# Node blocks of unequal width: a table of blocks with narrower ones at the end, and a faster schedule for the last node updates

A Trainium2 kernel in Tile, reviewed for correctness before it was run.

## The reference

~~~python
import numpy as np
import jax
import jax.numpy as jnp
def _softmax(x, axis=-1):
    return jax.nn.softmax(x, axis=axis)
def _gelu(x):
    return jax.nn.gelu(x, approximate=True)
def _silu(x):
    return jax.nn.silu(x)
def _sigmoid(x):
    return jax.nn.sigmoid(x)
def _layernorm(x, axis=-1, eps=1e-05):
    m = jnp.mean(x, axis=axis, keepdims=True)
    v = jnp.var(x, axis=axis, keepdims=True)
    return (x - m) / jnp.sqrt(v + eps)
def _scatter_add(tgt, idx, src, axis=0):
    return tgt.at[idx].add(src)
def _segment_sum(src, seg, n):
    return jax.ops.segment_sum(src, seg, n)
kernel_name = 'mk_gnn_preln_d1_gnn_r8_ce48a6'
def setup_inputs(seed: int=0):
    np.random.seed(seed)
    _w = jnp.asarray
    def _rec_inputs():
        import jax
        import jax.numpy as jnp
        _gk = jax.random.key(seed)
        x = -0.000202 + 1 * jax.random.normal(jax.random.fold_in(_gk, 1), (12500, 128), jnp.float32)
        src = jax.random.randint(jax.random.fold_in(_gk, 2), (400000,), 0, 12500, jnp.int32)
        dst = jax.random.randint(jax.random.fold_in(_gk, 3), (400000,), 0, 12500, jnp.int32)
        _o = jnp.argsort(dst, stable=True)
        src = src[_o]
        dst = dst[_o]
        edge_attr_32 = 0.000196303 + 1.00016 * jax.random.normal(jax.random.fold_in(_gk, 11), (400000, 32), jnp.float32)
        return (x, src, dst, edge_attr_32)
    x, src, dst, edge_attr_32 = _rec_inputs()
    def _L0_gnn_setup():
        import jax, jax.numpy as jnp
        import numpy as np
        N, E = (6250, 100000)
        ND, ED, OD = (128, 32, 128)
        key = jax.random.key(seed)
        ks = jax.random.split(key, 12)
        inp = {'x': jax.random.normal(ks[0], (N, ND), dtype=jnp.float32), 'ei': jax.random.randint(ks[1], (2, E), 0, N, dtype=jnp.int64), 'ea': jax.random.normal(ks[2], (E, ED), dtype=jnp.float32), 'w1': jax.random.normal(ks[3], (2 * ND + ED, OD), dtype=jnp.float32) / np.sqrt(2 * ND + ED), 'b1': jnp.zeros((OD,), dtype=jnp.float32), 'w2': jax.random.normal(ks[4], (OD, OD), dtype=jnp.float32) / np.sqrt(OD), 'b2': jnp.zeros((OD,), dtype=jnp.float32), 'w_ih': jax.random.normal(ks[5], (OD, 3 * ND), dtype=jnp.float32) / np.sqrt(OD), 'b_ih': jnp.zeros((3 * ND,), dtype=jnp.float32), 'w_hh': jax.random.normal(ks[6], (ND, 3 * ND), dtype=jnp.float32) / np.sqrt(ND), 'b_hh': jnp.zeros((3 * ND,), dtype=jnp.float32)}
        return inp
    _L0_gnn_all = _L0_gnn_setup()
    _L0_gnn_in = {k: v for k, v in _L0_gnn_all.items() if k in ('w1', 'b1', 'w2', 'b2', 'w_ih', 'b_ih', 'w_hh', 'b_hh')}
    del _L0_gnn_all
    return {'x': x, 'src': src, 'dst': dst, 'edge_attr_32': edge_attr_32, 'L0_gnn_w1': _L0_gnn_in['w1'], 'L0_gnn_b1': _L0_gnn_in['b1'], 'L0_gnn_w2': _L0_gnn_in['w2'], 'L0_gnn_b2': _L0_gnn_in['b2'], 'L0_gnn_w_ih': _L0_gnn_in['w_ih'], 'L0_gnn_b_ih': _L0_gnn_in['b_ih'], 'L0_gnn_w_hh': _L0_gnn_in['w_hh'], 'L0_gnn_b_hh': _L0_gnn_in['b_hh']}
def reference(x, src, dst, edge_attr_32, L0_gnn_w1, L0_gnn_b1, L0_gnn_w2, L0_gnn_b2, L0_gnn_w_ih, L0_gnn_b_ih, L0_gnn_w_hh, L0_gnn_b_hh):
    import jax
    import jax.numpy as jnp
    def _L0_gnn_ref(x, ei, ea, w1, b1, w2, b2, w_ih, b_ih, w_hh, b_hh):
        import jax, jax.numpy as jnp
        import numpy as np
        N, E = (6250, 100000)
        ND, ED, OD = (128, 32, 128)
        s, d = (ei[0], ei[1])
        h = jnp.concatenate([x[s], x[d], ea], axis=-1)
        m = jax.nn.relu(h @ w1 + b1) @ w2 + b2
        agg = jax.ops.segment_sum(m, d, num_segments=x.shape[0])
        gi = agg @ w_ih + b_ih
        gh = x @ w_hh + b_hh
        i_r, i_z, i_n = jnp.split(gi, 3, axis=-1)
        h_r, h_z, h_n = jnp.split(gh, 3, axis=-1)
        r = jax.nn.sigmoid(i_r + h_r)
        z = jax.nn.sigmoid(i_z + h_z)
        n = jnp.tanh(i_n + r * h_n)
        return (1.0 - z) * n + z * x
    edge_index = jnp.stack([src, dst])
    h = jnp.maximum(_layernorm(x, axis=-1), 0.0)
    x = x + _L0_gnn_ref(h, edge_index, edge_attr_32, L0_gnn_w1, L0_gnn_b1, L0_gnn_w2, L0_gnn_b2, L0_gnn_w_ih, L0_gnn_b_ih, L0_gnn_w_hh, L0_gnn_b_hh)
    return x
_drawn_inputs = setup_inputs
def setup_inputs(seed=0):
    import zlib
    import numpy as np
    out = dict(_drawn_inputs(seed))
    spreads = {'L0_gnn_b1': (0.0, 0.1),
     'L0_gnn_b2': (0.0, 0.1),
     'L0_gnn_b_ih': (0.0, 0.766),
     'L0_gnn_b_hh': (0.0, 0.8)}
    factors = {}
    for name, (base, spread) in spreads.items():
        noise = np.random.default_rng([zlib.crc32(name.encode()), seed]).standard_normal(out[name].shape)
        drawn = base * np.exp(spread * noise) if base else spread * noise
        out[name] = jnp.asarray(drawn.astype(out[name].dtype))
    for name, factor in factors.items():
        out[name] = (out[name] * factor).astype(out[name].dtype)
    return out
~~~

## The kernel before

This version passed the check below.

Parts that the change does not touch are left out, as marked.

~~~python
from contextlib import ExitStack
import concourse.bass as bass
import concourse.tile as tile
from concourse import mybir
from concourse._compat import with_exitstack
from concourse.masks import make_identity
F32 = mybir.dt.float32
F16 = mybir.dt.float16
I32 = mybir.dt.int32
U8 = mybir.dt.uint8
U16 = mybir.dt.uint16
BF16 = mybir.dt.bfloat16
ET = mybir.EngineType
AF = mybir.ActivationFunctionType
ALU = mybir.AluOpType
AX = mybir.AxisListType
N, E, D, DE = 12500, 400000, 128, 32
T = E // 128
GRP = 4
PAIR = 2 * GRP
SUP0 = T % PAIR
NP = T // PAIR + 1
NU = 2 * NP
V = 32
SHIFT = 8
LAST = N - V - SHIFT
BP, BW = 14, 512
NB = -(-NP // BP)
DMIN = 320
QP = 2
W = 96
NT = -(-N // 128)
NFULL = N // 128
BAT = (4,) + (8,) * 11 + (NFULL - 92, 1)
RAW = 10
GBUFS = 7
EARLY = 4
PLACE = 20
CH = PLACE * PAIR
LOAD = 32
PIECE = 4 * LOAD
STEP = {"act": 4, "dve": 8}
SPREAD = {"dve": 24, "act": 19}
NR = 12672
H_AT = 16512
@with_exitstack
def tile_gnn(ctx: ExitStack, tc: tile.TileContext, x, src, srcT, dstT, dstP, eaT, eaP, w1, b1, w2T, b2,
# ... lines 48 to 50 left out
    const = ctx.enter_context(tc.tile_pool(name="const", bufs=1))
    hT_all = const.tile([128, N], F32, name="hT_all")
    h_bytes = hT_all.bitcast(U8)
    gp = ctx.enter_context(tc.tile_pool(name="gp", bufs=GBUFS))
    p2 = ctx.enter_context(tc.tile_pool(name="p2", bufs=2))
    p3i = ctx.enter_context(tc.tile_pool(name="p3i", bufs=3))
    early = ExitStack()
    ge = early.enter_context(tc.tile_pool(name="ge", bufs=EARLY, side="right"))
    ps2 = ctx.enter_context(tc.tile_pool(name="ps2", bufs=2, space=bass.MemoryType.PSUM))
    ps1 = ctx.enter_context(tc.tile_pool(name="ps1", bufs=1, space=bass.MemoryType.PSUM))
    dram = ctx.enter_context(tc.tile_pool(name="dram", bufs=1, space=bass.MemoryType.DRAM))
    def tiles(k):
        return (0 if k == 0 else SUP0 + (k - 1) * PAIR, SUP0 + k * PAIR)
    def unit_tiles(u):
        k, h = divmod(u, 2)
# ... lines 66 to 70 left out
    for m, n in SPREAD.items():
        lo, hi = {"dve": (JOBS0 + 3, NP - 9), "act": (JOBS0 + 11, NP - 6)}[m]
        for i in range(n):
# ... lines 74 to 76 left out
            mode[k] = m
            order[m].append(k)
    src_i = {}
    def indices(c):
        if c * CH < T:
            n = min(CH, T - c * CH)
            src_i[c] = p3i.tile([128, CH], I32, name="src_i")
            nc.sync.dma_start(src_i[c][:, :n], srcT[:, c * CH:c * CH + n])
    indices(0)
    NPL = -(-NP // PLACE)
    dst_i = {}
    def dst_tile(c):
        if c >= NPL:
            return
        t0, t1 = tiles(c * PLACE)[0], tiles(min(NP, (c + 1) * PLACE) - 1)[1]
        dst_i[c] = p3i.tile([128, CH], I32, name="dst_i", bufs=2)
        nc.sync.dma_start(dst_i[c][:, :t1 - t0], dstT[:, t0:t1])
    ident = const.tile([128, 128], F32, name="ident")
    make_identity(nc, ident)
    iota = const.tile([128, V], F16, name="iota")
    nc.gpsimd.iota(iota, pattern=[[1, V]], base=0, channel_multiplier=0,
                   allow_small_or_imprecise_dtypes=True)
    A = dram.tile([N, D], F32, name="A")
    stats = dram.tile([N, 2], F32, name="stats")
    S = dram.tile([NR, D + 1], F32, name="S")
    G = {}
# ... lines 103 to 111 left out
    def gather(k):
# ... lines 113 to 115 left out
        G[k] = pool.tile([128, GRP, 2, D], F32, name="G")
# ... lines 117 to 125 left out
    RB = [const.tile([128, GRP, D + 4], F32, name=f"RB{i}") for i in range(3)]
    for r in RB:
        nc.vector.memset(r[:, :, D:], 1.0)
    OHB = [const.tile([128, GRP, 2, V], F32, name=f"OH{i}") for i in range(6)]
    nc.vector.memset(OHB[0], 0.0)
    w1a = const.tile([128, D], F32, name="w1a")
    nc.scalar.dma_start(w1a, w1[0:128, :])
    eps = const.tile([128, 1], F32, name="eps")
    nc.vector.memset(eps, 1e-5)
    ones = const.tile([1, 128], F32, name="ones")
    nc.vector.memset(ones, 1.0)
    brow = const.tile([33, 512], F32, name="brow")
    nc.vector.memset(brow, 0.0)
    zrow = const.tile([1, BW], BF16, name="zrow")
    nc.vector.memset(zrow, 0.0)
    RW = [const.tile([128, 2, D], F32, name=f"RW{i}") for i in range(4)]
# ... lines 142 to 144 left out
    def bn(pool, xs, P, n):
        b = pool.tile([128, 8, 6], F32, name="bn")
        mv = pool.tile([128, 8, 2], F32, name="mv")
# ... lines 148 to 152 left out
    def bn_sqrt(pool, mv, P, n):
        s = pool.tile([128, 8], F32, name="s")
        nc.scalar.activation(s[:P, :n], mv[:P, :n, 1], AF.Sqrt, bias=eps[:P, :])
        return mv, s
    def bn_fin(pool, st, mvs, P, n):
        mv, s = mvs
        y = pool.tile([128, 8], F32, name="y")
        nc.vector.reciprocal(y[:P, :n], s[:P, :n])
        v = pool.tile([128, 8], F32, name="v")
# ... lines 162 to 170 left out
    st_all = const.tile([128, NT, 2], F32, name="st_all")
    nc.vector.memset(st_all[:, NFULL, :], 0.0)
    with tc.tile_pool(name="pp", bufs=3) as pp:
# ... lines 174 to 183 left out
        def load(b):
            if b < len(bats):
                i0, n = bats[b]
                P = PB(b)
                xs[b] = pp.tile([128, 8, D], F32, name="xs", bufs=5)
# ... lines 189 to 203 left out
        w1b = const.tile([128, D], F32, name="w1b")
        nc.sync.dma_start(w1b, w1[128:256, :])
        wih_s = const.tile([128, 3 * D], F32, name="wih_s")
        nc.sync.dma_start(wih_s, wih)
        whh_s = const.tile([128, 3 * D], F32, name="whh_s")
        nc.sync.dma_start(whh_s, whh)
        w2T_s = const.tile([128, D], F32, name="w2T_s")
        nc.sync.dma_start(w2T_s, w2T)
        b2_s = const.tile([128, 1], F32, name="b2_s")
        nc.sync.dma_start(b2_s, b2.rearrange("(f o) -> f o", o=1))
        rows = const.tile([1, 6 * D + D], F32, name="rows")
# ... lines 215 to 221 left out
        base_d = const.tile([1, NP - 1], I32, name="base_d")
# ... lines 223 to 235 left out
        NC = len(chunks)
        for q in range(NC + 3):
# ... lines 238 to 242 left out
            if 1 <= q <= NC:
                b, i0, c, e, P, n0 = chunk(q - 1)
                pts[q - 1] = ps2.tile([128, 512], F32, name="oh")
# ... lines 246 to 250 left out
            if q >= 3:
                b, i0, c, e, P, n0 = chunk(q - 3)
                if c == 0:
                    asb[b] = pp.tile([128, 8, D], F32, name="asb", bufs=2)
                copy = nc.scalar.copy if q % 4 == 2 else nc.vector.tensor_copy
                copy(asb[b][:P, c:e, :], pas.pop(q - 3)[:P, :e - c, :])
            if q < NC:
# ... lines 258 to 262 left out
            if 1 <= q <= NC:
                b, i0, c, e, P, n0 = chunk(q - 1)
                copy = nc.scalar.copy if q % 4 == 0 else nc.vector.tensor_copy
                copy(columns(b, c, e), pts.pop(q - 1)[:, :(e - c) * P].rearrange(
                    "f (i p) -> f i p", i=e - c))
            if q >= 3:
                b, i0, c, e, P, n0 = chunk(q - 3)
                if e == bats[b][1]:
                    nc.sync.dma_start(nodes(A, i0, e, P), asb[b][:P, :e, :])
            if 2 <= q <= NC + 1:
                b, i0, c, e, P, n0 = chunk(q - 2)
                pas[q - 2] = ps2.tile([128, GRP, D], F32, name="pre")
                for j in range(c, e):
                    nc.tensor.matmul(pas[q - 2][:P, j - c, :], columns(b, j, j + 1)[:, 0, :],
                                     w1a, start=True, stop=True)
        for b0, b1, n in ((0, 1, BAT[0]), (1, 12, 8), (12, 13, BAT[12])):
            i0 = sum(BAT[:b0])
            for b in range(b0, b1):
                i = i0 + (b - b0) * n
                nc.sync.dma_start(
                    stats[i * 128:(i + n) * 128, :].rearrange("(p i) o -> p (i o)", i=n),
                    st_all[:, i:i + n, :].rearrange("p i o -> p (i o)"))
        nc.sync.dma_start(stats[NFULL * 128:N, :], st_all[:N - NFULL * 128, NFULL, :])
    p3 = ctx.enter_context(tc.tile_pool(name="p3", bufs=3, reuse_waits="tile"))
    TOT = p3.tile([128, 2 * BW - DMIN], F32, name="TOT", bufs=1)
    DEG = p3.tile([33, 2 * BW - DMIN], F32, name="DEG", bufs=1)
    nc.vector.memset(TOT, 0.0)
    nc.vector.memset(DEG, 0.0)
    nc.vector.memset(DEG[32:33, :BW], 1.0)
    dcol = p3.tile([128, NP + 128], F16, name="dcol", bufs=1)
    nc.vector.memset(dcol, 0.0)
    sums = p3.tile([2 * V, BP, D], F32, name="sums", bufs=1)
    base_f = const.tile([1, NP], F32, name="base_f")
    nc.vector.tensor_copy(base_f[:, 1:], base_d)
    nc.vector.memset(base_f[:, 0:1], 0.0)
    nc.vector.tensor_scalar(base_f, base_f, float(LAST), 0.0, op0=ALU.min, op1=ALU.max)
    base_b = p3.tile([128, NP, 2], F32, name="base_b", bufs=1)
    pm = ps1.tile([128, 512], F32, name="misc")
    nc.tensor.matmul(pm[:, :NP], ones, base_f, start=True, stop=True)
    nc.vector.tensor_copy(base_b[:, :, 0], pm[:, :NP])
    nc.vector.tensor_scalar(base_b[:, :, 1], pm[:, :NP], float(SHIFT), None, op0=ALU.add)
    place_c = const.tile([2 * V, 1], F32, name="place_c")
    nc.gpsimd.iota(place_c, pattern=[[0, 1]], base=0, channel_multiplier=1,
                   allow_small_or_imprecise_dtypes=True)
    node_of = p3.tile([2 * V, NP], F32, name="node_of", bufs=1)
    for a in range(2):
        s = slice(V * a, V * (a + 1))
        nc.vector.tensor_scalar(node_of[s, :], base_b[s, :, a], place_c[s, :], float(-V * a),
                                op0=ALU.add, op1=ALU.add)
    blk_f = const.tile([1, NB], F32, name="blk_f")
    nc.vector.tensor_scalar(blk_f, base_f[:, ::BP], float(N - BW), None, op0=ALU.min)
    blk_i = const.tile([1, NB], I32, name="blk_i")
    nc.vector.tensor_copy(blk_i, blk_f)
    off_f = const.tile([1, NB, 16], F32, name="off_f")
    off_i = const.tile([1, NB, 16], I32, name="off_i")
    base_i = const.tile([1, NB, 16], I32, name="base_i")
    step_f = const.tile([1, NB], F32, name="step_f")
    step_i = const.tile([1, NB], I32, name="step_i")
    nc.vector.memset(off_f, 0.0)
    for k0, k1, b0, b1_, n in ((0, (NB - 1) * BP, 0, NB - 1, BP),
                               ((NB - 1) * BP, NP, NB - 1, NB, NP - (NB - 1) * BP)):
        nc.vector.tensor_tensor(
            off_f[:, b0:b1_, :n], base_f[:, k0:k1].rearrange("o (b n) -> o b n", n=n),
            blk_f[:, b0:b1_, None].to_broadcast([1, b1_ - b0, n]), op=ALU.subtract)
        nc.vector.tensor_copy(base_i[:, b0:b1_, :n],
                              base_f[:, k0:k1].rearrange("o (b n) -> o b n", n=n))
    nc.vector.tensor_scalar(off_i, off_f, float(BW - V - SHIFT), 0.0, op0=ALU.min, op1=ALU.max)
    nc.vector.tensor_tensor(step_f[:, 1:], blk_f[:, 1:], blk_f[:, :-1], op=ALU.subtract)
    nc.vector.memset(step_f[:, 0:1], float(BW))
    step_c = const.tile([1, NB], F32, name="step_c")
    nc.vector.tensor_scalar(step_c, step_f, float(BW), float(DMIN), op0=ALU.min, op1=ALU.max)
    nc.vector.tensor_copy(step_i, step_c)
    nc.vector.tensor_tensor(step_f, step_f, step_c, op=ALU.not_equal)
    dloc = const.tile([128, T], F16, name="dloc")
    lim = const.tile([128, 2, NPL], F32, name="lim")
    def place(c):
        if c >= NPL:
            return
        k0, k1 = c * PLACE, min(NP, (c + 1) * PLACE)
        t0, t1 = tiles(k0)[0], tiles(k1 - 1)[1]
        df = p2.tile([128, CH], F32, name="dst_f")
        nc.vector.tensor_copy(df[:, :t1 - t0], dst_i.pop(c)[:, :t1 - t0])
        if k0 == 0:
            for a in range(2):
                e = min(SUP0, (a + 1) * GRP)
                nc.vector.tensor_scalar(dloc[:, a * GRP:e], df[:, a * GRP:e],
                                        float(-SHIFT * a), None, op0=ALU.add)
        kb = max(k0, 1)
        tb = tiles(kb)[0]
        nc.vector.tensor_tensor(
            dloc[:, tb:t1].rearrange("p (k t) -> p k t", t=GRP),
            df[:, tb - t0:t1 - t0].rearrange("p (k t) -> p k t", t=GRP),
            base_b[:, kb:k1, :].rearrange("p k a -> p (k a)")[:, :, None].to_broadcast(
                [128, 2 * (k1 - kb), GRP]), op=ALU.subtract)
        nc.vector.tensor_reduce(lim[:, 0, c:c + 1], dloc[:, t0:t1], AX.X, ALU.max)
        nc.vector.tensor_reduce(lim[:, 1, c:c + 1], dloc[:, t0:t1], AX.X, ALU.min)
    place(0)
    dst_tile(1)
    b1b = const.tile([128, D], F32, name="b1b")
    pm = ps1.tile([128, 512], F32, name="nd")
    nc.tensor.matmul(pm[:, :D], ones, rows[:, 768:896], start=True, stop=True)
    nc.vector.tensor_copy(b1b, pm[:, :D])
    w2ih = const.tile([128, 3 * D], F32, name="w2ih")
    def node_setup():
        pm = ps1.tile([128, 512], F32, name="nd")
        nc.tensor.matmul(pm[:, :384], w2T_s, wih_s, start=True, stop=True)
        nc.vector.tensor_copy(w2ih, pm[:, :384])
        pm = ps1.tile([128, 512], F32, name="misc")
        nc.tensor.matmul(pm[0:1, :384], b2_s, wih_s, start=True, stop=True)
        nc.vector.tensor_copy(brow[0:1, :384], pm[0:1, :384])
        nc.vector.tensor_tensor(rows[:, 0:256], rows[:, 0:256], rows[:, 384:640], op=ALU.add)
        nc.vector.tensor_copy(brow[32:33, 0:384], rows[:, 0:384])
        nc.vector.tensor_copy(brow[32:33, 384:512], rows[:, 640:768])
    spot = const.tile([2 * V, V + SHIFT], F32, name="spot")
    spot_h = const.tile([128, V + SHIFT], F16, name="spot_h")
    nc.vector.memset(spot, 0.0)
    nc.vector.memset(spot_h, 0.0)
    nc.vector.tensor_copy(spot[0:V, 0:V], ident[0:V, 0:V])
    nc.vector.tensor_copy(spot[V:2 * V, SHIFT:SHIFT + V], ident[V:2 * V, V:2 * V])
    nc.vector.tensor_copy(spot_h[:2 * V, :], spot)
    flag = const.tile([1, 1], I32, name="flag")
    def check_windows():
        m = const.tile([128, 2], F32, name="lim1")
        nc.vector.tensor_reduce(m[:, 0:1], lim[:, 0, :], AX.X, ALU.max)
        nc.vector.tensor_reduce(m[:, 1:2], lim[:, 1, :], AX.X, ALU.min)
        bad = const.tile([128, 2], F32, name="bad")
        nc.vector.tensor_scalar(bad[:, 0:1], m[:, 0:1], float(V - 1), None, op0=ALU.is_gt)
        nc.vector.tensor_scalar(bad[:, 1:2], m[:, 1:2], 0.0, None, op0=ALU.is_lt)
        one = const.tile([128, 1], F32, name="one")
        nc.vector.tensor_tensor(one, bad[:, 0:1], bad[:, 1:2], op=ALU.max)
        pm = ps2.tile([128, 512], F32, name="oh")
        nc.tensor.transpose(pm[0:1, :128], one, ident)
        f = const.tile([1, 8], F32, name="flags")
        nc.vector.tensor_reduce(f[:, 0:1], pm[0:1, :128], AX.X, ALU.max)
        nc.vector.tensor_reduce(f[:, 6:7], off_f, AX.XY, ALU.max)
        nc.vector.tensor_reduce(f[:, 7:8], off_f, AX.XY, ALU.min)
        nc.vector.tensor_scalar(f[:, 1:2], f[:, 6:7], float(BW - V - SHIFT), None, op0=ALU.is_gt)
        nc.vector.tensor_scalar(f[:, 5:6], f[:, 7:8], 0.0, None, op0=ALU.is_lt)
        nc.vector.tensor_reduce(f[:, 2:3], step_f, AX.X, ALU.max)
        nc.vector.tensor_scalar(f[:, 3:4], blk_f[:, NB - 1:NB], float(N - BW), None,
                                op0=ALU.not_equal)
        nc.vector.tensor_copy(f[:, 4:5], f[:, 5:6])
        nc.vector.tensor_reduce(f[:, 6:7], f[:, 0:6], AX.X, ALU.max)
        nc.vector.tensor_copy(flag, f[:, 6:7])
    Ls, Ds, OH, RT, HE, SEG = ({} for _ in range(6))
    hand = {}
    def fetch(q):
        if q * QP >= NP:
            return
        n = min(QP, NP - q * QP)
        Ls[q] = p3.tile([128, QP * 512], F32, name="L")
        c = slice(q * QP * 512, (q * QP + n) * 512)
        nc.sync.dma_start(Ls[q][2 * V:, :n * 512], eaP[:, c])
    def fetch_d(q):
        if q * QP >= NP:
            return
        n = min(QP, NP - q * QP)
        c = slice(q * QP * 512, (q * QP + n) * 512)
        Ds[q] = p3.tile([2 * V, QP * 512], I32, name="Ld")
        for a in range(2):
            nc.sync.dma_start(Ds[q][V * a:V * (a + 1), :n * 512],
                              dstP[a:a + 1, c].to_broadcast([V, n * 512]))
    def onehot_T(k):
        if k >= NP:
            return
        c = slice((k % QP) * 512, (k % QP + 1) * 512)
        nc.vector.tensor_scalar(Ls[k // QP][:2 * V, c], Ds[k // QP][:, c], node_of[:, k:k + 1],
                                None, op0=ALU.is_equal)
    bases, PB_, HW = {}, {}, {}
    def window_copy(k):
        if k >= NP:
            return
        b = k // BP
        if k % BP == 0:
            n = min(BP, NP - k)
            _, vals = nc.values_load_multi_w_load_instructions(
                base_i[0:1, b, 0:n], engines=[ET.DVE], min_val=0, max_val=LAST,
                skip_runtime_bounds_check_because="clamped above")
            for i, v in enumerate(vals):
                bases[k + i] = v
        HW[k] = p3.tile([128, 2, V], F32, name="hw", bufs=3)
        s = hT_all[:, bass.ds(bases.pop(k), V + SHIFT)]
        nc.vector.tensor_copy(HW[k], bass.AP(tensor=s.tensor, offset=s.offset,
                                             ap=[list(s.ap[0]), [SHIFT, 2], [1, V]]))
    def window_product(k):
        if k >= NP:
            return
        PB_[k] = ps2.tile([128, 512], F32, name="oh")
        nc.tensor.matmul(PB_[k][:2 * V, :D], HW.pop(k).rearrange("p a v -> p (a v)"), w1b,
                         start=True, stop=True)
    def window_rows(k):
        if k >= NP:
# ... lines 455 to 459 left out
    def onehot(k):
        if k >= NP:
            return
        t0, t1 = tiles(k)
        OH[k] = OHB[k % len(OHB)]
        for a in range(2) if k == 0 else (None,):
            if a is None:
                o, s = OH[k].rearrange("p j a v -> p a j v"), slice(t0, t1)
                d = dloc[:, s].rearrange("p (a j) -> p a j", a=2)[:, :, :, None]
                shape = [128, 2, GRP, V]
                i = iota[:, None, None, :]
            else:
                e = min(t1, (a + 1) * GRP)
                o, d = OH[k][:, :e - a * GRP, a, :], dloc[:, a * GRP:e, None]
                shape = [128, e - a * GRP, V]
                i = iota[:, None, :]
            nc.vector.tensor_tensor(o, d.to_broadcast(shape), i.to_broadcast(shape),
                                    op=ALU.is_equal)
    def unit(u):
# ... lines 479 to 486 left out
    def raw_stats(u):
        if u < 2 * RAW:
            l = slots(u)
            HE[u] = bn_sqrt(p2, bn(p2, lambda j: unit(u)[:, l[j], :], 128, len(l)), 128, len(l))
    def raw_fin(u):
        if u < 2 * RAW:
            n = len(slots(u))
            st = p2.tile([128, GRP, 2], F32, name="st_raw", bufs=4)
            bn_fin(p2, st[:, :n, :], HE[u], 128, n)
            HE[u] = st
    def raw_turn(u):
        if u < 2 * RAW:
            l = slots(u)
            pt = ps1.tile([128, 512], F32, name="misc")
            for i, s in enumerate(l):
                nc.tensor.transpose(pt[:, i * 128:(i + 1) * 128], unit(u)[:, s, :], ident)
            hT = p3.tile([128, 512], F32, name="hTe", bufs=2)
            nc.vector.tensor_copy(hT[:, :len(l) * 128], pt[:, :len(l) * 128])
            HE[u] = hT
    PP = {}
    def pre(u):
# ... lines 508 to 510 left out
        PP[u] = ps2.tile([128, GRP, D], F32, name="pre")
        for i in range(2):
            c0 = (k % QP) * 512 + (2 * h + i) * 128
            raw = u in HE or k in hand
            nc.tensor.matmul(PP[u][:, 2 * i:2 * i + 2, :], Ls[k // QP][:, c0:c0 + 128], RW[k % 4],
                             start=True, stop=not raw)
            if raw:
                l = unit_tiles(u)
                for n, (t, j, a) in enumerate(l):
                    if j % 2 == i:
                        if k in hand:
                            c = (a * GRP + j) * 128
                            cols = hand[k][:, c:c + 128]
                        else:
                            cols = HE[u][:, n * 128:(n + 1) * 128]
                        nc.tensor.matmul(PP[u][:, 2 * i + a, :], cols, w1a, start=False,
                                         stop=n + 1 == len(l) or l[n + 1][1] != j)
    def add(u):
        if u >= NU:
            return
        if u in HE or u // 2 in hand:
            RT[u] = PP.pop(u)
            HE.pop(u, None)
            if u % 2:
                hand.pop(u // 2, None)
        else:
            RT[u] = unit(u)
            nc.vector.tensor_tensor(RT[u], PP.pop(u), RT[u], op=ALU.add)
    def relu(u):
# ... lines 540 to 543 left out
        if u % 2:
            G.pop(u // 2, None)
    def seg(u):
        k, h = divmod(u, 2)
        if h == 0:
            SEG[k] = ps2.tile([128, 512], F32, name="seg")
            nc.tensor.matmul(SEG[k][:2 * V, :D + 1], zrow[:, :2 * V], zrow[:, :D + 1],
                             start=True, stop=False)
        l = unit_tiles(u)
        rest = l if h else l + unit_tiles(u + 1)
        for i, (t, j, a) in enumerate(l):
            nc.tensor.matmul(SEG[k][V * a:V * (a + 1), :D + 1], OH[k][:, j, a, :],
                             RB[u % 3][:, (j % 2) * 2 + a, :D + 1], start=False,
                             stop=all(b != a for _, _, b in rest[i + 1:]))
    def take(k):
        if k < 0:
            return
        pm = SEG.pop(k)
        nc.vector.tensor_copy(sums[:, k % BP, :], pm[:2 * V, :D])
        nc.scalar.copy(dcol[:2 * V, NP - 1 - k:NP - k], pm[:2 * V, D:D + 1])
    def node(b):
        def carry(o, p, d):
            m = BW - DMIN
            nc.vector.tensor_tensor(o[:, 0:m], p[:, 0:m], o[:, bass.ds(d, m)] if b else
                                    o[:, BW:BW + m], op=ALU.add)
            nc.vector.tensor_copy(o[:, m:BW], p[:, m:BW])
        g0 = nc.sync.value_load(blk_i[0:1, b:b + 1], min_val=0, max_val=N - BW)
        xb = p3.tile([128, 4, D], F32, name="xb", bufs=1)
        nc.sync.dma_start(xb, x[bass.ds(g0, BW), :].rearrange("(p i) f -> p i f", i=4))
        n = min(BP, NP - b * BP)
        _, offs = nc.values_load_multi_w_load_instructions(
            off_i[0:1, b, 0:n], engines=[ET.PE], min_val=0, max_val=BW - V - SHIFT,
            skip_runtime_bounds_check_because="clamped above")
        pt = ps1.tile([128, 512], F32, name="nd")
        pd = ps1.tile([128, 512], F32, name="misc")
        nc.tensor.matmul(pt, zrow[:, :128], zrow, start=True, stop=False)
        for i in range(n):
            nc.tensor.matmul(pt[:, bass.ds(offs[i], V + SHIFT)], sums[:, i, :], spot,
                             start=False, stop=i == n - 1)
        nc.tensor.matmul(pd, zrow[:, :128], zrow, start=True, stop=False)
        for i in range(n):
            c = NP - 1 - (b * BP + i)
            nc.tensor.matmul(pd[:, bass.ds(offs[i], V + SHIFT)], dcol[:, c:c + 128], spot_h,
                             start=False, stop=i == n - 1)
        d = nc.vector.value_load(step_i[0:1, b:b + 1], min_val=DMIN, max_val=BW)
        yield 1
        carry(TOT, pt, d)
        carry(DEG[0:1, :], pd[0:1, :], d)
        yield 1
        g = nc.tensor.value_load(blk_i[0:1, b:b + 1], min_val=0, max_val=N - BW)
        hT = hT_all[:, bass.ds(g, BW)]
        def gate(name, i, with_h, with_s):
            c = slice(i * D, (i + 1) * D)
            ci = slice(2 * D, 3 * D) if i == 3 else c
            pg = ps1.tile([128, 512], F32, name=name)
            nc.tensor.matmul(pg, brow[:, c], DEG[:, :BW], start=True, stop=False)
            if with_h:
                nc.tensor.matmul(pg, whh_s[:, ci], hT, start=False, stop=not with_s)
            if with_s:
                nc.tensor.matmul(pg, w2ih[:, ci], TOT[:, :BW], start=False, stop=True)
            return pg
        def temp():
            return p3.tile([128, BW], F32, name="gt", bufs=3)
        pr = gate("nd", 0, True, True)
        yield 1
        r = temp()
        nc.scalar.activation(r, pr, AF.Sigmoid)
        ph = gate("misc", 3, True, False)
        yield 1
        t = temp()
        nc.vector.tensor_tensor(t, r, ph, op=ALU.mult)
        pi = gate("nd", 2, False, True)
        yield 1
        nc.vector.tensor_tensor(t, t, pi, op=ALU.add)
        pz = gate("misc", 1, True, True)
        yield 1
        nc.scalar.activation(t, t, AF.Tanh)
        z = temp()
        nc.scalar.activation(z, pz, AF.Sigmoid)
        yield 1
        gv = nc.vector.value_load(blk_i[0:1, b:b + 1], min_val=0, max_val=N - BW)
        q = r
        nc.vector.tensor_tensor(q, hT_all[:, bass.ds(gv, BW)], t, op=ALU.subtract)
        yield 1
        nc.vector.tensor_tensor(q, q, z, op=ALU.mult)
        yield 1
        nc.vector.tensor_tensor(q, q, t, op=ALU.add)
        yield 1
        po = ps1.tile([128, 512], F32, name="nd")
        for i in range(4):
            nc.tensor.transpose(po[:, i * D:(i + 1) * D], q[:, i::4], ident)
        yield 1
        nc.vector.tensor_tensor(xb, xb, po.rearrange("p (i f) -> p i f", i=4), op=ALU.add)
        yield 4
        nc.sync.dma_start(out[bass.ds(g0, BW), :].rearrange("(p i) f -> p i f", i=4), xb)
    def gates_mm(pn, S, dg, hT):
        nc.tensor.matmul(pn[:W, :], dg, brow, start=True, stop=False)
        nc.tensor.matmul(pn[:W, 0:256], hT, whh_s[:, 0:256], start=False, stop=False)
        nc.tensor.matmul(pn[:W, 384:512], hT, whh_s[:, 256:384], start=False, stop=False)
        nc.tensor.matmul(pn[:W, 0:384], S, w2ih, start=False, stop=True)
    def gates(pool, pn, xi, h):
        rz = pool.tile([W, 256], F32, name="rz")
        nc.scalar.activation(rz, pn[:W, 0:256], AF.Sigmoid)
        t = pool.tile([W, D], F32, name="t")
        nc.vector.tensor_tensor(t, rz[:, 0:128], pn[:W, 384:512], op=ALU.mult)
        nc.vector.tensor_tensor(t, t, pn[:W, 256:384], op=ALU.add)
        nn = pool.tile([W, D], F32, name="nn")
        nc.scalar.activation(nn, t, AF.Tanh)
        d = pool.tile([W, D], F32, name="d")
        nc.vector.tensor_tensor(d, h, nn, op=ALU.subtract)
        o = pool.tile([W, D], F32, name="o")
        nc.vector.tensor_tensor(o, xi, nn, op=ALU.add)
# ... lines 656 to 661 left out
    NJ = len(by_hand)
    at = const.tile([NJ, PAIR * 128], I32, name="at")
    def job_indices(r):
        t0 = tiles(by_hand[r])[0]
        nc.sync.dma_start(at[r:r + 1, :], src[t0 * 128:(t0 + PAIR) * 128].rearrange(
            "(o e) -> o e", o=1))
    def column(v):
        return h_bytes[:, bass.ds(v - H_AT, 4)]
    def one_by_one(m, k):
        et = {"act": ET.Activation, "dve": ET.DVE}[m]
        r = by_hand.index(k)
        hand[k] = pj[0].tile([128, PAIR * 128], F32, name=f"HE_{m}")
        he = hand[k].bitcast(U8)
        for e0 in range(0, PAIR * 128, LOAD):
            _, vals = nc.values_load_multi_w_load_instructions(
                at[r:r + 1, e0:e0 + LOAD], engines=[et], min_val=H_AT, max_val=H_AT + 4 * (N - 1),
                skip_runtime_bounds_check_because="src holds numbers of nodes")
            if m == "act":
# ... lines 680 to 685 left out
            if e0 % PIECE == 0:
                both = pj[0].tile([128, PIECE // 2, 4], U16, name="both")
# ... lines 688 to 698 left out
    for m, kl in order.items():
        start = 2 * JOBS0
        for k in kl:
            end = 2 * k - 4
            jobs.setdefault(start, []).append((m, k, end - start))
            start = end
    live = {}
    PH = 4
    def run_jobs(u, phase):
        if u == 2 * JOBS0 and phase == 0:
            early.close()
            pj.append(late.enter_context(tc.tile_pool(name="pj", bufs=2, side="right")))
        if phase == 0:
            for m, k, span in jobs.get(u, ()):
                live[m] = [one_by_one(m, k), u, span, PAIR * 128 // STEP[m], 0]
        for m, job in list(live.items()):
            it, start, span, steps, done = job
            want = -(-steps * ((u - start) * PH + phase + 1) // (span * PH))
            while job[4] < want:
                job[4] += 1
# ... lines 719 to 722 left out
    def gathers(u):
        while asked[0] < NP and (asked[0] in mode or 2 * taker[asked[0]] + 1 < u + 2):
            gather(asked[0])
            asked[0] += 1
# ... lines 727 to 756 left out
    for u in range(-7, 0):
        stages(u)
    nodes_left = []
    def step(left):
        if left:
            q = left[0]
            if q[1] > 1:
                q[1] -= 1
            else:
                q[1] = next(q[0], None)
                if q[1] is None:
                    left.pop(0)
    for u in range(NU):
        k, h = divmod(u, 2)
        gathers(u)
        if h == 0:
            if k % QP == 0:
                fetch_d(k // QP + 3)
                fetch(k // QP + 2)
            if k % BP == 0 and k:
                nodes_left.append([node(k // BP - 1), 2])
            if k % PLACE == 1:
                indices(k // PLACE + 2)
            if k % PLACE == 5:
                place(k // PLACE + 1)
                dst_tile(k // PLACE + 2)
            if k == NP - 20:
                check_windows()
        for r in range(2 * u, min(2 * u + 2, NJ)):
            job_indices(r)
        if u == 2 * JOBS0 - 2:
            nc.vector.tensor_scalar(at, at, 4.0, float(H_AT), op0=ALU.mult, op1=ALU.add)
        def other(phase):
            run_jobs(u, phase)
            if h == 0 and phase == 1:
                window_product(k + 3)
            if h == 1 and phase == 1:
                window_rows(k + 3)
            if h == 1 and phase == 2:
                window_copy(k + 4)
            if h == 0 and phase == 3:
                take(k - 1)
            if phase == 3:
                step(nodes_left)
        other(0)
        stages(u)
# ... lines 803 to 808 left out
    take(NP - 1)
    nodes_left.append([node(NB - 1), 0])
    for it, _ in nodes_left:
        run(it)
    late.close()
    fb = ctx.enter_context(tc.tile_pool(name="fb", bufs=1, side="right"))
    def general_setup():
        z = fb.tile([128, 11 * (D + 1)], F32, name="z")
        nc.vector.memset(z, 0.0)
        Sv = S.rearrange("(p r) f -> p (r f)", p=128)
        for i in range(9):
            nc.sync.dma_start(Sv[:, i * 11 * (D + 1):(i + 1) * 11 * (D + 1)], z)
        low = fb.tile([128, 128], F32, name="low")
        nc.gpsimd.iota(low, pattern=[[-1, 128]], base=0, channel_multiplier=1,
                       allow_small_or_imprecise_dtypes=True)
        nc.vector.tensor_scalar(low, low, 0.0, None, op0=ALU.is_gt)
        spare = fb.tile([128, 1], F32, name="spare")
        nc.gpsimd.iota(spare, pattern=[[1, 1]], base=N, channel_multiplier=1,
                       allow_small_or_imprecise_dtypes=True)
        return low, spare
    def rows_of(o, table, idx):
        nc.gpsimd.indirect_dma_start(
            out=o, out_offset=None, in_=table,
            in_offset=bass.IndirectOffsetOnAxis(ap=idx[:, 0:1], axis=0))
    def general_edges(i, low, spare):
        isrc = fb.tile([128, 1], I32, name="isrc")
        nc.sync.dma_start(isrc, srcT[:, bass.ds(i, 1)])
        idst = fb.tile([128, 1], I32, name="idst")
        nc.sync.dma_start(idst, dstT[:, bass.ds(i, 1)])
        ea = fb.tile([128, 128], F32, name="ea")
        nc.sync.dma_start(ea[64:96, :], eaT[:, bass.ds(i * 128, 128)])
        ag = fb.tile([128, D], F32, name="ag")
        rows_of(ag, A, isrc)
        xd = fb.tile([128, D], F32, name="xd")
        rows_of(xd, x, idst)
        sd = fb.tile([128, 2], F32, name="sd")
        rows_of(sd, stats, idst)
        relu_norm(xd, xd, sd)
        pm = ps1.tile([128, 512], F32, name="misc")
        nc.tensor.transpose(pm[:, :D], xd, ident)
        hT = fb.tile([128, D], F32, name="hT")
        nc.vector.tensor_copy(hT, pm[:, :D])
        pn = ps1.tile([128, 512], F32, name="nd")
        nc.tensor.matmul(pn[:, :D], hT, w1b, start=True, stop=False)
        nc.tensor.matmul(pn[:, :D], ea[64:96, :], RW[0][64:96, 0, :], start=False, stop=True)
        R = fb.tile([128, D + 1], F32, name="R1")
        nc.vector.tensor_tensor(ag, ag, b1b, op=ALU.add)
# ... lines 856 to 858 left out
        df = fb.tile([128, 1], F32, name="df")
        nc.vector.tensor_copy(df, idst)
        dw = fb.tile([128, 128], F32, name="dw")
        nc.vector.tensor_copy(dw, df.to_broadcast([128, 128]))
        pm = ps1.tile([128, 512], F32, name="misc")
        nc.tensor.transpose(pm[:, :128], dw, ident)
        M = fb.tile([128, 128], F32, name="M")
        nc.vector.tensor_tensor(M, pm[:, :128], dw, op=ALU.is_equal)
        pn = ps1.tile([128, 512], F32, name="nd")
        nc.tensor.matmul(pn[:, :D + 1], M, R, start=True, stop=True)
        nc.vector.tensor_tensor(M, M, low, op=ALU.mult)
        cnt = fb.tile([128, 1], F32, name="cnt")
        nc.vector.tensor_reduce(cnt, M, AX.X, ALU.max)
        mv = fb.tile([128, 1], F32, name="mv1")
# ... lines 873 to 875 left out
        ito = fb.tile([128, 1], I32, name="ito")
        nc.vector.tensor_copy(ito, mv)
        sg = fb.tile([128, D + 1], F32, name="sg")
# ... lines 879 to 883 left out
    def general_nodes(sl):
        xn = fb.tile([W, D], F32, name="xn")
        nc.sync.dma_start(xn, x[sl, :])
        sn = fb.tile([W, 2], F32, name="sn")
        nc.sync.dma_start(sn, stats[sl, :])
        Sn = fb.tile([W, D + 1], F32, name="Sn")
        nc.sync.dma_start(Sn, S[sl, :])
        h = fb.tile([W, D], F32, name="hn")
        relu_norm(h, xn, sn)
        pm = ps1.tile([128, 512], F32, name="misc")
# ... lines 894 to 896 left out
        hT = fb.tile([128, W], F32, name="hnT")
        nc.vector.tensor_copy(hT, pm[:, 0:W])
        ST = fb.tile([128, W], F32, name="SnT")
        nc.vector.tensor_copy(ST, pm[:, 128:128 + W])
        nc.vector.tensor_copy(DEG[0:1, :W], pm[0:1, 256:256 + W])
        pn = ps1.tile([128, 512], F32, name="nd")
# ... lines 903 to 913 left out
_OUTS = [((12500, 128), 'float32')]
# ... lines 915 to 926 left out
def kernel(**inputs):
# ... lines 928 to 952 left out
    for name, v in ins.items():
        v = _np.ascontiguousarray(v)
        arrays[f"in_{name}"] = v
        args.append(nc.dram_tensor(f"in_{name}", v.shape, _mybir.dt.from_np(v.dtype),
                                   kind="ExternalInput").ap())
    for i, (shape, dtype) in enumerate(_OUTS):
        dt = _mybir.dt.from_np(_np.dtype(dtype))
        args.append(nc.dram_tensor(f"out_{i}", shape, dt, kind="ExternalOutput").ap())
# ... lines 961 to 965 left out
~~~

## The change

The node phase used 28 blocks of 512 columns, with 14 windows each and 13 in the last, so a long node update was left over after the last edges. The change replaces this with a table, `BLOCKS`, whose last blocks shrink to 320, 256 and 128 columns. Clamps, carries, gate matmuls, transposes and DMAs all follow each block's own width. Near the end, `steps` advances the pending node update two and then four times per unit, so that little node work remains after the edge loop.

~~~diff
--- before.py
+++ after.py
@@ -24,10 +24,13 @@
 V = 32
 SHIFT = 8
 LAST = N - V - SHIFT
 BP, BW = 14, 512
-NB = -(-NP // BP)
 DMIN = 320
+BLOCKS = [(BP * b, BP, BW) for b in range(26)] + [(364, 12, BW), (376, 7, 320), (383, 6, 256), (389, 2, 128)]
+NB = len(BLOCKS)
+NW = 27
+LEAST = [DMIN] * (NW + 1) + [192, 128]
 QP = 2
 W = 96
 NT = -(-N // 128)
 NFULL = N // 128
@@ -309,29 +312,36 @@
         s = slice(V * a, V * (a + 1))
         nc.vector.tensor_scalar(node_of[s, :], base_b[s, :, a], place_c[s, :], float(-V * a),
                                 op0=ALU.add, op1=ALU.add)
     blk_f = const.tile([1, NB], F32, name="blk_f")
-    nc.vector.tensor_scalar(blk_f, base_f[:, ::BP], float(N - BW), None, op0=ALU.min)
+    groups = [(0, NW - 1, 0, BP, BW)] + [(b, b + 1) + BLOCKS[b] for b in range(NW - 1, NB)]
+    for b0, b1_, k0, n, w in groups:
+        nc.vector.tensor_scalar(blk_f[:, b0:b1_], base_f[:, k0:k0 + (b1_ - b0 - 1) * n + 1:n], float(N - w),
+                                None, op0=ALU.min)
     blk_i = const.tile([1, NB], I32, name="blk_i")
     nc.vector.tensor_copy(blk_i, blk_f)
     off_f = const.tile([1, NB, 16], F32, name="off_f")
     off_i = const.tile([1, NB, 16], I32, name="off_i")
     base_i = const.tile([1, NB, 16], I32, name="base_i")
     step_f = const.tile([1, NB], F32, name="step_f")
     step_i = const.tile([1, NB], I32, name="step_i")
     nc.vector.memset(off_f, 0.0)
-    for k0, k1, b0, b1_, n in ((0, (NB - 1) * BP, 0, NB - 1, BP),
-                               ((NB - 1) * BP, NP, NB - 1, NB, NP - (NB - 1) * BP)):
-        nc.vector.tensor_tensor(
-            off_f[:, b0:b1_, :n], base_f[:, k0:k1].rearrange("o (b n) -> o b n", n=n),
-            blk_f[:, b0:b1_, None].to_broadcast([1, b1_ - b0, n]), op=ALU.subtract)
-        nc.vector.tensor_copy(base_i[:, b0:b1_, :n],
-                              base_f[:, k0:k1].rearrange("o (b n) -> o b n", n=n))
-    nc.vector.tensor_scalar(off_i, off_f, float(BW - V - SHIFT), 0.0, op0=ALU.min, op1=ALU.max)
+    off_c = const.tile([1, NB, 16], F32, name="off_c")
+    nc.vector.memset(off_c, 0.0)
+    step_c = const.tile([1, NB], F32, name="step_c")
     nc.vector.tensor_tensor(step_f[:, 1:], blk_f[:, 1:], blk_f[:, :-1], op=ALU.subtract)
     nc.vector.memset(step_f[:, 0:1], float(BW))
-    step_c = const.tile([1, NB], F32, name="step_c")
-    nc.vector.tensor_scalar(step_c, step_f, float(BW), float(DMIN), op0=ALU.min, op1=ALU.max)
+    for b0, b1_, k0, n, w in groups:
+        ks = base_f[:, k0:k0 + (b1_ - b0) * n].rearrange("o (b n) -> o b n", n=n)
+        nc.vector.tensor_tensor(off_f[:, b0:b1_, :n], ks,
+                                blk_f[:, b0:b1_, None].to_broadcast([1, b1_ - b0, n]), op=ALU.subtract)
+        nc.vector.tensor_copy(base_i[:, b0:b1_, :n], ks)
+        nc.vector.tensor_scalar(off_c[:, b0:b1_, :n], off_f[:, b0:b1_, :n], float(w - V - SHIFT), 0.0,
+                                op0=ALU.min, op1=ALU.max)
+        nc.vector.tensor_scalar(step_c[:, b0:b1_], step_f[:, b0:b1_], float(BLOCKS[max(b0 - 1, 0)][2]),
+                                float(LEAST[b0]), op0=ALU.min, op1=ALU.max)
+    nc.vector.tensor_copy(off_i, off_c)
+    nc.vector.tensor_tensor(off_f, off_f, off_c, op=ALU.not_equal)
     nc.vector.tensor_copy(step_i, step_c)
     nc.vector.tensor_tensor(step_f, step_f, step_c, op=ALU.not_equal)
     dloc = const.tile([128, T], F16, name="dloc")
     lim = const.tile([128, 2, NPL], F32, name="lim")
@@ -393,17 +403,13 @@
         pm = ps2.tile([128, 512], F32, name="oh")
         nc.tensor.transpose(pm[0:1, :128], one, ident)
         f = const.tile([1, 8], F32, name="flags")
         nc.vector.tensor_reduce(f[:, 0:1], pm[0:1, :128], AX.X, ALU.max)
-        nc.vector.tensor_reduce(f[:, 6:7], off_f, AX.XY, ALU.max)
-        nc.vector.tensor_reduce(f[:, 7:8], off_f, AX.XY, ALU.min)
-        nc.vector.tensor_scalar(f[:, 1:2], f[:, 6:7], float(BW - V - SHIFT), None, op0=ALU.is_gt)
-        nc.vector.tensor_scalar(f[:, 5:6], f[:, 7:8], 0.0, None, op0=ALU.is_lt)
+        nc.vector.tensor_reduce(f[:, 1:2], off_f, AX.XY, ALU.max)
         nc.vector.tensor_reduce(f[:, 2:3], step_f, AX.X, ALU.max)
-        nc.vector.tensor_scalar(f[:, 3:4], blk_f[:, NB - 1:NB], float(N - BW), None,
+        nc.vector.tensor_scalar(f[:, 3:4], blk_f[:, NB - 1:NB], float(N - BLOCKS[-1][2]), None,
                                 op0=ALU.not_equal)
-        nc.vector.tensor_copy(f[:, 4:5], f[:, 5:6])
-        nc.vector.tensor_reduce(f[:, 6:7], f[:, 0:6], AX.X, ALU.max)
+        nc.vector.tensor_reduce(f[:, 6:7], f[:, 0:4], AX.X, ALU.max)
         nc.vector.tensor_copy(flag, f[:, 6:7])
     Ls, Ds, OH, RT, HE, SEG = ({} for _ in range(6))
     hand = {}
     def fetch(q):
@@ -428,14 +434,16 @@
         c = slice((k % QP) * 512, (k % QP + 1) * 512)
         nc.vector.tensor_scalar(Ls[k // QP][:2 * V, c], Ds[k // QP][:, c], node_of[:, k:k + 1],
                                 None, op0=ALU.is_equal)
     bases, PB_, HW = {}, {}, {}
+    def block(k):
+        return max(b for b in range(NB) if BLOCKS[b][0] <= k)
     def window_copy(k):
         if k >= NP:
             return
-        b = k // BP
-        if k % BP == 0:
-            n = min(BP, NP - k)
+        b = block(k)
+        k0, n, _ = BLOCKS[b]
+        if k == k0:
             _, vals = nc.values_load_multi_w_load_instructions(
                 base_i[0:1, b, 0:n], engines=[ET.DVE], min_val=0, max_val=LAST,
                 skip_runtime_bounds_check_because="clamped above")
             for i, v in enumerate(vals):
@@ -558,53 +566,57 @@
     def take(k):
         if k < 0:
             return
         pm = SEG.pop(k)
-        nc.vector.tensor_copy(sums[:, k % BP, :], pm[:2 * V, :D])
+        nc.vector.tensor_copy(sums[:, k - BLOCKS[block(k)][0], :], pm[:2 * V, :D])
         nc.scalar.copy(dcol[:2 * V, NP - 1 - k:NP - k], pm[:2 * V, D:D + 1])
     def node(b):
+        k0, n, w = BLOCKS[b]
+        before = BLOCKS[max(b - 1, 0)][2]
         def carry(o, p, d):
-            m = BW - DMIN
+            m = before - LEAST[b]
             nc.vector.tensor_tensor(o[:, 0:m], p[:, 0:m], o[:, bass.ds(d, m)] if b else
                                     o[:, BW:BW + m], op=ALU.add)
-            nc.vector.tensor_copy(o[:, m:BW], p[:, m:BW])
-        g0 = nc.sync.value_load(blk_i[0:1, b:b + 1], min_val=0, max_val=N - BW)
-        xb = p3.tile([128, 4, D], F32, name="xb", bufs=1)
-        nc.sync.dma_start(xb, x[bass.ds(g0, BW), :].rearrange("(p i) f -> p i f", i=4))
-        n = min(BP, NP - b * BP)
+            if m < w:
+                nc.vector.tensor_copy(o[:, m:w], p[:, m:w])
+            if w < before:
+                nc.vector.memset(o[:, w:before], 0.0)
+        g0 = nc.sync.value_load(blk_i[0:1, b:b + 1], min_val=0, max_val=N - w)
+        xb = p3.tile([128, 4, D], F32, name="xb", bufs=1)[:w // 4, :, :]
+        nc.sync.dma_start(xb, x[bass.ds(g0, w), :].rearrange("(p i) f -> p i f", i=4))
         _, offs = nc.values_load_multi_w_load_instructions(
-            off_i[0:1, b, 0:n], engines=[ET.PE], min_val=0, max_val=BW - V - SHIFT,
+            off_i[0:1, b, 0:n], engines=[ET.PE], min_val=0, max_val=w - V - SHIFT,
             skip_runtime_bounds_check_because="clamped above")
-        pt = ps1.tile([128, 512], F32, name="nd")
-        pd = ps1.tile([128, 512], F32, name="misc")
-        nc.tensor.matmul(pt, zrow[:, :128], zrow, start=True, stop=False)
+        pt = ps1.tile([128, 512], F32, name="nd")[:, :w]
+        pd = ps1.tile([128, 512], F32, name="misc")[:, :w]
+        nc.tensor.matmul(pt, zrow[:, :128], zrow[:, :w], start=True, stop=False)
         for i in range(n):
             nc.tensor.matmul(pt[:, bass.ds(offs[i], V + SHIFT)], sums[:, i, :], spot,
                              start=False, stop=i == n - 1)
-        nc.tensor.matmul(pd, zrow[:, :128], zrow, start=True, stop=False)
+        nc.tensor.matmul(pd, zrow[:, :128], zrow[:, :w], start=True, stop=False)
         for i in range(n):
-            c = NP - 1 - (b * BP + i)
+            c = NP - 1 - (k0 + i)
             nc.tensor.matmul(pd[:, bass.ds(offs[i], V + SHIFT)], dcol[:, c:c + 128], spot_h,
                              start=False, stop=i == n - 1)
-        d = nc.vector.value_load(step_i[0:1, b:b + 1], min_val=DMIN, max_val=BW)
+        d = nc.vector.value_load(step_i[0:1, b:b + 1], min_val=LEAST[b], max_val=before)
         yield 1
         carry(TOT, pt, d)
         carry(DEG[0:1, :], pd[0:1, :], d)
         yield 1
-        g = nc.tensor.value_load(blk_i[0:1, b:b + 1], min_val=0, max_val=N - BW)
-        hT = hT_all[:, bass.ds(g, BW)]
+        g = nc.tensor.value_load(blk_i[0:1, b:b + 1], min_val=0, max_val=N - w)
+        hT = hT_all[:, bass.ds(g, w)]
         def gate(name, i, with_h, with_s):
             c = slice(i * D, (i + 1) * D)
             ci = slice(2 * D, 3 * D) if i == 3 else c
-            pg = ps1.tile([128, 512], F32, name=name)
-            nc.tensor.matmul(pg, brow[:, c], DEG[:, :BW], start=True, stop=False)
+            pg = ps1.tile([128, 512], F32, name=name)[:, :w]
+            nc.tensor.matmul(pg, brow[:, c], DEG[:, :w], start=True, stop=False)
             if with_h:
                 nc.tensor.matmul(pg, whh_s[:, ci], hT, start=False, stop=not with_s)
             if with_s:
-                nc.tensor.matmul(pg, w2ih[:, ci], TOT[:, :BW], start=False, stop=True)
+                nc.tensor.matmul(pg, w2ih[:, ci], TOT[:, :w], start=False, stop=True)
             return pg
         def temp():
-            return p3.tile([128, BW], F32, name="gt", bufs=3)
+            return p3.tile([128, BW], F32, name="gt", bufs=3)[:, :w]
         pr = gate("nd", 0, True, True)
         yield 1
         r = temp()
         nc.scalar.activation(r, pr, AF.Sigmoid)
@@ -620,23 +632,23 @@
         nc.scalar.activation(t, t, AF.Tanh)
         z = temp()
         nc.scalar.activation(z, pz, AF.Sigmoid)
         yield 1
-        gv = nc.vector.value_load(blk_i[0:1, b:b + 1], min_val=0, max_val=N - BW)
+        gv = nc.vector.value_load(blk_i[0:1, b:b + 1], min_val=0, max_val=N - w)
         q = r
-        nc.vector.tensor_tensor(q, hT_all[:, bass.ds(gv, BW)], t, op=ALU.subtract)
+        nc.vector.tensor_tensor(q, hT_all[:, bass.ds(gv, w)], t, op=ALU.subtract)
         yield 1
         nc.vector.tensor_tensor(q, q, z, op=ALU.mult)
         yield 1
         nc.vector.tensor_tensor(q, q, t, op=ALU.add)
         yield 1
-        po = ps1.tile([128, 512], F32, name="nd")
+        po = ps1.tile([128, 512], F32, name="nd")[:w // 4, :]
         for i in range(4):
             nc.tensor.transpose(po[:, i * D:(i + 1) * D], q[:, i::4], ident)
         yield 1
         nc.vector.tensor_tensor(xb, xb, po.rearrange("p (i f) -> p i f", i=4), op=ALU.add)
         yield 4
-        nc.sync.dma_start(out[bass.ds(g0, BW), :].rearrange("(p i) f -> p i f", i=4), xb)
+        nc.sync.dma_start(out[bass.ds(g0, w), :].rearrange("(p i) f -> p i f", i=4), xb)
     def gates_mm(pn, S, dg, hT):
         nc.tensor.matmul(pn[:W, :], dg, brow, start=True, stop=False)
         nc.tensor.matmul(pn[:W, 0:256], hT, whh_s[:, 0:256], start=False, stop=False)
         nc.tensor.matmul(pn[:W, 384:512], hT, whh_s[:, 256:384], start=False, stop=False)
@@ -765,17 +777,20 @@
             else:
                 q[1] = next(q[0], None)
                 if q[1] is None:
                     left.pop(0)
+    def steps(k, phase):
+        hurry = 1 if k < BLOCKS[NW][0] else 2 if k < BLOCKS[-1][0] else 4
+        return phase >= 4 - hurry
     for u in range(NU):
         k, h = divmod(u, 2)
         gathers(u)
         if h == 0:
             if k % QP == 0:
                 fetch_d(k // QP + 3)
                 fetch(k // QP + 2)
-            if k % BP == 0 and k:
-                nodes_left.append([node(k // BP - 1), 2])
+            if k and k == BLOCKS[block(k)][0]:
+                nodes_left.append([node(block(k) - 1), 2])
             if k % PLACE == 1:
                 indices(k // PLACE + 2)
             if k % PLACE == 5:
                 place(k // PLACE + 1)
@@ -795,9 +810,9 @@
             if h == 1 and phase == 2:
                 window_copy(k + 4)
             if h == 0 and phase == 3:
                 take(k - 1)
-            if phase == 3:
+            for _ in range(steps(k, phase)):
                 step(nodes_left)
         other(0)
         stages(u)
         other(1)
~~~

## The check

The check is the build for the chip, then a run in the instruction-level simulator with its race detector on. The run must end, and the outputs must be finite and agree with the reference within bounds. The ways it can end:

A. it passes
B. a data race: two accesses to the same memory (SBUF, PSUM or DRAM) that nothing orders, a PSUM bank conflict among them
C. a semaphore race: a wait that different increments can meet, or an increment or clear that is not ordered with a wait and can change what the wait sees
D. deadlock or hang: instructions wait on each other for ever, whether the build finds the cycle, the simulator stops, or the run times out
E. NaN or inf turns up in an output or on the way
F. wrong values: finite, but they differ from the reference by more than the check allows
G. a read of memory that was never written or still holds another tile's data, or an access out of bounds
H. the build refuses the kernel: no space, an operand or instruction that the hardware rules do not allow, or a check of the builder such as low-precision accumulation
I. the chip stops the program with an error

## The review, before the run

**Table.** NP is 391. The blocks start at 0, 14, …, 350, 364, 376, 383 and 389, and 389 + 2 = 391, so every window belongs to one block. Group 0 reads `base_f[:, 0:351:14]`, which is 26 elements, and `ks` is 364 = 26·14. Both are right.

**Clamps and flag.** One window advances about 32 nodes.
- Offsets reach about 192 of 280 in block 27 and about 160 of 216 in block 28. In block 29 they reach at most 12460 − 12372 = 88 of 88.
- Steps are about 384, 224 and 128 or more, against floors of 320, 192 and 128.
- `blk_f[NB-1]` clamps to 12372, as the flag expects.
- The flag therefore stays 0, and the general path does not repair anything.

**Carry.** m is 192, 192, 128 and 128 for blocks 26 to 29.
- Reads reach at most `before + m`, which is 704, 704, 448 and 384.
- Columns past the previous width are zero: those from 512 on by the first memsets of `TOT` and `DEG`, and the others because `nc.vector.memset(o[:, w:before], 0.0)` clears 320:512 and then 256:320.
- d ≥ m in every block, so source and destination do not overlap. Block 29 has m = w, and the copy is skipped. Safe.

**PSUM.** The zero matmul covers `[:, :w]`, and offsets end at w − 40, so every accumulating write lands on columns already written. This agrees with the flag rules of the Trainium skill's "PSUM — Partial Sum Buffer". Transposes into `po[:w // 4, :]` have matching shapes. The `nd` and `misc` tiles are still used by one node at a time, so no deadlock appears.

**Output overlap.** Each later block covers the tail of the one before: 128 columns at block 27, 96 at block 28 and 128 at block 29. The order of the writes is as before.

**Space.** `off_c` and the wider tables add about 2.3 KB per partition. A count of the visible tiles comes to about 212,000 bytes, against about 212,800. This is tight but appears to fit.

**Schedule of `sums` and `dcol`: the least trusted place.** `take(k - 1)` writes `sums[:, k - BLOCKS[block(k)][0], :]` for its window, and one column of `dcol`. It runs at `if h == 0 and phase == 3`. The first segment of `node(b)` reads all n slots. Only program order makes the reader follow the writer: Tile tracks dependencies in the order in which the code is written.

The node is queued as `[node(block(k) - 1), 2]` at the top of the unit. The first `step` counts 2 down to 1, and the second runs the first segment.
- hurry 1: the steps fall at phase 3 of u = 2k and phase 3 of u = 2k + 1, after the take.
- hurry 2 (k = 376, 383): the steps fall at phases 2 and 3 of u = 2k. Inside `other(3)` the take precedes the step, so this is still right.
- hurry 4 (k = 389, u = 778): `phase >= 4 - hurry` is true from phase 0.
  - No older node delays it. `node(27)` starts at u = 766 and ends at u = 774 with two steps per unit.
  - Phase 0 counts down, and phase 1 runs the first segment of `node(28)`.
  - `take(388)` comes only at phase 3 of that unit.

Block 28 holds windows 383 to 388, so `node(28)` reads slot 5 before window 388 is stored there. The slot still holds window 381, written by block 27 (381 − 376 = 5). For the degree, `dcol` column 390 − 388 = 2 is still the zero of the memset.

The sums of window 388 are therefore lost. Those of window 381 are added at its offset, and its degrees are missing. Block 29 carries this into about 32 to 40 nodes near 12404, which pass through sigmoid and tanh with wrong inputs. When `take(388)` later overwrites slot 5, nothing reads it: block 29 uses slots 0 and 1.

Both memories were initialised, and Tile orders the late write after the read. Neither the race detector nor the unwritten-memory check has anything to report. The numbers are finite and wrong.

**Chances:** A 6, B 2, C 1, D 2, E 1, F 80, G 2, H 5, I 1.
Forecast: F

## The result

The version gave wrong values.

~~~text
output 0 (12500, 128): relative error 2.648e-02 (under 2e-2 is asked for); farthest at (12424, 48): 6.544061660766602 for 2.1634576320648193
~~~

## The repair

A later version passed the same check. Against the failing version:

~~~diff
--- before.py
+++ after.py
@@ -782,20 +782,18 @@
         hurry = 1 if k < BLOCKS[NW][0] else 2 if k < BLOCKS[-1][0] else 4
         return phase >= 4 - hurry
     for u in range(NU):
         k, h = divmod(u, 2)
         gathers(u)
         if h == 0:
             if k % QP == 0:
                 fetch_d(k // QP + 3)
                 fetch(k // QP + 2)
-            if k and k == BLOCKS[block(k)][0]:
-                nodes_left.append([node(block(k) - 1), 2])
             if k % PLACE == 1:
                 indices(k // PLACE + 2)
             if k % PLACE == 5:
                 place(k // PLACE + 1)
                 dst_tile(k // PLACE + 2)
             if k == NP - 20:
                 check_windows()
         for r in range(2 * u, min(2 * u + 2, NJ)):
             job_indices(r)
@@ -805,18 +803,22 @@
             run_jobs(u, phase)
             if h == 0 and phase == 1:
                 window_product(k + 3)
             if h == 1 and phase == 1:
                 window_rows(k + 3)
             if h == 1 and phase == 2:
                 window_copy(k + 4)
             if h == 0 and phase == 3:
                 take(k - 1)
+                if k and k == BLOCKS[block(k)][0]:
+                    for it, _ in nodes_left:
+                        run(it)
+                    nodes_left[:] = [[node(block(k) - 1), 1 if k > BLOCKS[NW][0] else 2]]
             for _ in range(steps(k, phase)):
                 step(nodes_left)
         other(0)
         stages(u)
         other(1)
         other(2)
         seg(u)
         if u == 0:
             node_setup()
~~~

## Which parts matter

Each of these was run through the same check:

- only the part of the repair at lines 791 to 792 (from `if k and k == BLOCKS[block(k)][0]:`) of the failing version: produced NaN or inf ("output 0 (12500, 128): relative error nan (under 2e-2 is asked for); farthest at (0, 0): nan for -1.4529483318328857; 1583616 of 1600000 elements are not finite")
- only the part of the repair at lines 814 to 814 (from `for _ in range(steps(k, phase)):`) of the failing version: gave wrong values, as before

## Why

The fault is that `node(28)` is started before its last window has been stored. Three lines cause it together:
- `nodes_left.append([node(block(k) - 1), 2])` queues the node at the top of the unit.
- `hurry = 1 if k < BLOCKS[NW][0] else 2 if k < BLOCKS[-1][0] else 4` allows a step in every phase once k reaches 389.
- `take(k - 1)` runs only at `if h == 0 and phase == 3`.

Block 28 is `(383, 6, 256)`, windows 383 to 388. It is queued at k = 389, u = 778. The step of phase 0 lowers the count from 2 to 1, and the step of phase 1 runs the first segment, which emits the matmuls that read `sums[:, i, :]` and `dcol[:, c:c + 128]` for all six windows. `take(388)` is emitted at phase 3 of the same unit. No older node delays this: a node needs 17 steps, and `node(27)` is done by u = 774.

Slot 5 still holds window 381 of block 27 (381 − 376 = 5), so its sums go in at window 388's offset. Column 390 − 388 = 2 of `dcol` is still zero from its memset, so window 388's degrees are missing. Block 29 does not mend this, because it carries block 28's totals and uses slots 0 and 1.

The message fits. SUP0 is 5, so window 388 holds edge tiles 5 + 387·8 = 3101 to 3108. That is edge 396,928 onward, or nodes of about 12404 to 12436 at 32 edges per node. The worst row, 12424, lies inside. All values are finite, because both memories were initialised.

At the other block starts the count of 2 was enough. With hurry 1 the first segment falls in the next unit. With hurry 2 (k = 376 and 383) it falls in phase 3, after the take.

The repair moves the queueing to directly after `take(k - 1)` in phase 3. No step of a node can then come before the store of its last window, whatever the hurry. This cures the order; the check is untouched.

The two parts of the repair need each other:
- Removing the old queueing alone leaves only `node(NB - 1)` after the loop. It writes 128 rows of 128, or 16,384 elements, and 1,600,000 − 16,384 = 1,583,616 is exactly the count of elements that are not finite.
- Adding the new queueing alone still gives wrong values. The early start remains in the first copy of `node(28)`. By the code, each block but the last is also queued twice, and from block 1 on its carry is applied to a `TOT` that already holds that block. The second copy of `node(28)` is queued after the take and reads the stored window, so by the code the repeated carry can account for the wrong values; the run does not separate the two.

Within the added lines, by count, `run(it)` over `nodes_left` finds nothing unfinished with these blocks: older nodes end at u = 744, 760 and 774, before 752, 766 and 778. The starting count `1 if k > BLOCKS[NW][0] else 2` changes when the node's segments run, not whether they follow the take, since any step now follows it. Neither was run separately. A starting count of 4 for k = 389 in the old place would also put the first segment after the take; not run.

The table, clamps, carries and operand widths are the same in the version that passed, so they are not the fault. How much of the 2.648e-02 comes from the sums and how much from the degrees is not shown.

## On a chip

It would also give wrong values on a chip: the matmuls that read slot 5 and the `dcol` column are emitted before the copies that fill them, so ordering by dependencies keeps the wrong order. This rests on the code; no run on a chip is shown.

## The review in hindsight

The review was right in cause and letter. The deciding step was to count the hurry values separately against the phase of the take: "Phase 0 counts down, and phase 1 runs the first segment of `node(28)`", while "`take(388)` comes only at phase 3 of that unit." It also checked that no older node in the queue would delay the start, which could have hidden the fault. It placed the damage at "about 32 to 40 nodes near 12404", and the farthest element is in row 12424. It also named what is read instead, window 381 and a zero degree column, which explains why no checker of races or unwritten memory spoke first. No real flaw shows in the steps that decide the result.

## What to carry to other kernels

When a change speeds up a schedule of emitted work, recount every start delay that was measured in steps: a count of 2 that reached past the producer at one or two steps per unit no longer did so at four. Queue the consumer directly after the line that emits its last input, as the repair does, so that its place after that line does not depend on the pace, and check as well that it reads its slots before later producers write them again. An instruction emitted before its producer reads what the memory held before; where that had been written earlier, the fault can show up as wrong numbers alone.
